# Second-pass image traffic on the sync queue: output stores and image reloads regrouped into bursts

A Trainium2 kernel in raw Bass, reviewed for correctness before it was run.

## The reference

~~~python
import numpy as np
import jax
import jax.numpy as jnp
def _softmax(x, axis=-1):
    return jax.nn.softmax(x, axis=axis)
def _gelu(x):
    return jax.nn.gelu(x, approximate=True)
def _silu(x):
    return jax.nn.silu(x)
def _sigmoid(x):
    return jax.nn.sigmoid(x)
def _layernorm(x, axis=-1, eps=1e-5):
    m = jnp.mean(x, axis=axis, keepdims=True)
    v = jnp.var(x, axis=axis, keepdims=True)
    return (x - m) / jnp.sqrt(v + eps)
def _scatter_add(tgt, idx, src, axis=0):
    return tgt.at[idx].add(src)
def _segment_sum(src, seg, n):
    return jax.ops.segment_sum(src, seg, n)
kernel_name = 'mk_conv_seq_d1_conv_nchw32_8a6eb4'
def setup_inputs(seed: int = 0):
    np.random.seed(seed)
    _w = jnp.asarray
    def _rec_inputs():
        import jax
        import jax.numpy as jnp
        _gk = jax.random.key(seed)
        x = -7.109e-05 + 0.9999 * jax.random.normal(jax.random.fold_in(_gk, 1), (8, 32, 512, 512), jnp.float32)
        return x
    x = _rec_inputs()
    def _L0_conv_setup():
        import jax, jax.numpy as jnp
        import numpy as np
        from jax import lax
        _H = np.array([0.11154074335008017, 0.4946238903983854, 0.7511339080215775, 0.3152503517092432, -0.22626469396516913, -0.12976686756709563, 0.09750160558707936, 0.02752286553001629, -0.031582039318031156, 0.0005538422009938016, 0.004777257511010651, -0.00107730108499558])
        _L = 12
        _RLO = _H
        _RHI = _H[::-1].copy()
        _RHI[1::2] *= -1.0
        _ANA = np.stack([_RLO, _RHI])
        _SYN = np.stack([_RLO[::-1], _RHI[::-1]])
        _LEVEL = 4
        def _afb1d(x, axis):
            x = jnp.moveaxis(x, axis, -1)
            N = x.shape[-1]
            out = (N + _L - 1) // 2
            p = 2 * (out - 1) - N + _L
            pad = [(0, 0)] * (x.ndim - 1) + [(p // 2, (p + 1) // 2)]
            xp = jnp.pad(x, pad, mode='symmetric')
            lead = xp.shape[:-1]
            xf = xp.reshape(-1, 1, xp.shape[-1])
            k = jnp.asarray(_ANA, x.dtype)[:, None, :]
            y = lax.conv_general_dilated(xf, k, (2,), 'VALID', dimension_numbers=('NCH', 'OIH', 'NCH'))
            y = y.reshape(*lead, 2, out)
            lo = jnp.moveaxis(y[..., 0, :], -1, axis)
            hi = jnp.moveaxis(y[..., 1, :], -1, axis)
            return (lo, hi)
        def _sfb1d(lo, hi, axis):
            lo = jnp.moveaxis(lo, axis, -1)
            hi = jnp.moveaxis(hi, axis, -1)
            lead = lo.shape[:-1]
            N = lo.shape[-1]
            xf = jnp.stack([lo.reshape(-1, N), hi.reshape(-1, N)], axis=1)
            k = jnp.asarray(_SYN, lo.dtype)[None, :, :]
            y = lax.conv_general_dilated(xf, k, (1,), [(1, 1)], lhs_dilation=(2,), dimension_numbers=('NCH', 'OIH', 'NCH'))
            y = y[:, 0].reshape(*lead, 2 * N + 2 - _L)
            return jnp.moveaxis(y, -1, axis)
        def _dwt2(x, J):
            ll, yh = (x, [])
            for _ in range(J):
                lo, hi = _afb1d(ll, -1)
                ll, lh = _afb1d(lo, -2)
                hl, hh = _afb1d(hi, -2)
                yh.append(jnp.stack([lh, hl, hh], axis=2))
            return (ll, yh)
        def _idwt2(yl, yh):
            ll = yl
            for h in yh[::-1]:
                if ll.shape[-2] > h.shape[-2]:
                    ll = ll[..., :-1, :]
                if ll.shape[-1] > h.shape[-1]:
                    ll = ll[..., :-1]
                lo = _sfb1d(ll, h[:, :, 0], -2)
                hi = _sfb1d(h[:, :, 1], h[:, :, 2], -2)
                ll = _sfb1d(lo, hi, -1)
            return ll
        key = jax.random.key(seed)
        k0, k1, k2 = jax.random.split(key, 3)
        B, CIN, COUT, HW = (8, 32, 32, 512)
        HC = 42
        scale = 1.0 / (CIN * COUT)
        x = jax.random.normal(k0, (B, CIN, HW, HW), dtype=jnp.float32)
        w_yl = scale * jax.random.uniform(k1, (CIN, COUT, HC, HC), dtype=jnp.float32)
        w_yh = scale * jax.random.uniform(k2, (CIN, COUT, 3, HC, HC), dtype=jnp.float32)
        return {'x': x, 'w_yl': w_yl, 'w_yh': w_yh}
    _L0_conv_all = _L0_conv_setup()
    _L0_conv_in = {k: v for k, v in _L0_conv_all.items() if k in ('w_yl', 'w_yh', )}
    del _L0_conv_all
    return {
        "x": x,
        "L0_conv_w_yl": _L0_conv_in["w_yl"],
        "L0_conv_w_yh": _L0_conv_in["w_yh"],
    }
def reference(x, L0_conv_w_yl, L0_conv_w_yh):
    import jax
    import jax.numpy as jnp
    def _L0_conv_ref(x, w_yl, w_yh):
        import jax, jax.numpy as jnp
        import numpy as np
        from jax import lax
        _H = np.array([0.11154074335008017, 0.4946238903983854, 0.7511339080215775, 0.3152503517092432, -0.22626469396516913, -0.12976686756709563, 0.09750160558707936, 0.02752286553001629, -0.031582039318031156, 0.0005538422009938016, 0.004777257511010651, -0.00107730108499558])
        _L = 12
        _RLO = _H
        _RHI = _H[::-1].copy()
        _RHI[1::2] *= -1.0
        _ANA = np.stack([_RLO, _RHI])
        _SYN = np.stack([_RLO[::-1], _RHI[::-1]])
        _LEVEL = 4
        def _afb1d(x, axis):
            x = jnp.moveaxis(x, axis, -1)
            N = x.shape[-1]
            out = (N + _L - 1) // 2
            p = 2 * (out - 1) - N + _L
            pad = [(0, 0)] * (x.ndim - 1) + [(p // 2, (p + 1) // 2)]
            xp = jnp.pad(x, pad, mode='symmetric')
            lead = xp.shape[:-1]
            xf = xp.reshape(-1, 1, xp.shape[-1])
            k = jnp.asarray(_ANA, x.dtype)[:, None, :]
            y = lax.conv_general_dilated(xf, k, (2,), 'VALID', dimension_numbers=('NCH', 'OIH', 'NCH'))
            y = y.reshape(*lead, 2, out)
            lo = jnp.moveaxis(y[..., 0, :], -1, axis)
            hi = jnp.moveaxis(y[..., 1, :], -1, axis)
            return (lo, hi)
        def _sfb1d(lo, hi, axis):
            lo = jnp.moveaxis(lo, axis, -1)
            hi = jnp.moveaxis(hi, axis, -1)
            lead = lo.shape[:-1]
            N = lo.shape[-1]
            xf = jnp.stack([lo.reshape(-1, N), hi.reshape(-1, N)], axis=1)
            k = jnp.asarray(_SYN, lo.dtype)[None, :, :]
            y = lax.conv_general_dilated(xf, k, (1,), [(1, 1)], lhs_dilation=(2,), dimension_numbers=('NCH', 'OIH', 'NCH'))
            y = y[:, 0].reshape(*lead, 2 * N + 2 - _L)
            return jnp.moveaxis(y, -1, axis)
        def _dwt2(x, J):
            ll, yh = (x, [])
            for _ in range(J):
                lo, hi = _afb1d(ll, -1)
                ll, lh = _afb1d(lo, -2)
                hl, hh = _afb1d(hi, -2)
                yh.append(jnp.stack([lh, hl, hh], axis=2))
            return (ll, yh)
        def _idwt2(yl, yh):
            ll = yl
            for h in yh[::-1]:
                if ll.shape[-2] > h.shape[-2]:
                    ll = ll[..., :-1, :]
                if ll.shape[-1] > h.shape[-1]:
                    ll = ll[..., :-1]
                lo = _sfb1d(ll, h[:, :, 0], -2)
                hi = _sfb1d(h[:, :, 1], h[:, :, 2], -2)
                ll = _sfb1d(lo, hi, -1)
            return ll
        yl, yh = _dwt2(x, _LEVEL)
        yl_out = jnp.einsum('bixy,ioxy->boxy', yl, w_yl)
        yh_out = yh[:-1] + [jnp.einsum('bicxy,iocxy->bocxy', yh[-1], w_yh)]
        return _idwt2(yl_out, yh_out)
    def _gn(v, G=16, eps=1e-5):
        B_, C_, H_, W_ = v.shape
        g = v.reshape(B_, G, C_ // G, H_, W_)
        m = jnp.mean(g, axis=(2, 3, 4), keepdims=True)
        s = jnp.var(g, axis=(2, 3, 4), keepdims=True)
        return ((g - m) / jnp.sqrt(s + eps)).reshape(v.shape)
    def _ln_c(v, eps=1e-6):
        m = jnp.mean(v, axis=1, keepdims=True)
        s = jnp.var(v, axis=1, keepdims=True)
        return (v - m) / jnp.sqrt(s + eps)
    def _ln_t(v, eps=1e-5):
        m = jnp.mean(v, axis=-1, keepdims=True)
        s = jnp.var(v, axis=-1, keepdims=True)
        return (v - m) / jnp.sqrt(s + eps)
    def _to_tokens(v):
        B_, C_, H_, W_ = v.shape
        return v.reshape(B_, C_, H_ * W_).transpose(0, 2, 1)
    def _from_tokens(t, like):
        B_, C_, H_, W_ = like.shape
        return t.transpose(0, 2, 1).reshape(B_, C_, H_, W_)
    x = _L0_conv_ref(x, L0_conv_w_yl, L0_conv_w_yh)
    return x
_drawn_inputs = setup_inputs
def setup_inputs(seed=0):
    import zlib
    import numpy as np
    out = dict(_drawn_inputs(seed))
    spreads = {}
    factors = {'L0_conv_w_yl': 200.0, 'L0_conv_w_yh': 200.0}
    for name, (base, spread) in spreads.items():
        noise = np.random.default_rng([zlib.crc32(name.encode()), seed]).standard_normal(out[name].shape)
        drawn = base * np.exp(spread * noise) if base else spread * noise
        out[name] = jnp.asarray(drawn.astype(out[name].dtype))
    for name, factor in factors.items():
        out[name] = (out[name] * factor).astype(out[name].dtype)
    return out
~~~

## The kernel before

This version passed the check below.

~~~python
from contextlib import ExitStack
import numpy as np
import concourse.bass as bass
from concourse import mybir
from concourse.alu_op_type import AluOpType as ALU
F32 = mybir.dt.float32
P = 128
BATCH, CHANNELS, SIZE = 8, 32, 512
IMAGES = BATCH * CHANNELS
ROW_RUN = SIZE // P
SEGS = SIZE // P
BANDS, COEFS = 2, 42
ROWS = BANDS * COEFS
NEAR, STEP3, TILE = 25, 16, 32
SLOTS = 8
TURNS = IMAGES // SLOTS
TURNS_BATCH = CHANNELS // SLOTS
GROUP = 4
HALVES = SLOTS // GROUP
Q = 4
LINES = ROWS // Q
STEPS = -(-LINES // 4)
FULL = LINES // 4
U = 14
PARTS = ROWS // U
WBUFS = 3
QB = Q * BATCH
W_CHUNK = U * 4 * CHANNELS
EARLY = 6
LO = np.array([0.11154074335008017, 0.4946238903983854, 0.7511339080215775, 0.3152503517092432,
               -0.22626469396516913, -0.12976686756709563, 0.09750160558707936, 0.02752286553001629,
               -0.031582039318031156, 0.0005538422009938016, 0.004777257511010651, -0.00107730108499558])
TAPS = len(LO)
HI = LO[::-1] * np.where(np.arange(TAPS) % 2, -1.0, 1.0)
LEVELS = 4
def analysis(n, taps):
    out = (n + TAPS - 1) // 2
    pad = (2 * (out - 1) - n + TAPS) // 2
    m = np.zeros((out, n))
    for r in range(out):
        for k in range(TAPS):
            c = 2 * r + k - pad
            c = -1 - c if c < 0 else c
            c = 2 * n - 1 - c if c >= n else c
            m[r, c] += taps[k]
    return m
def synthesis(n, taps):
    m = np.zeros((2 * n + 2 - TAPS, n))
    for s in range(m.shape[0]):
        for r in range(n):
            k = s + TAPS - 2 - 2 * r
            if 0 <= k < TAPS:
                m[s, r] = taps[k]
    return m
def low(levels):
    a, s, sizes = np.eye(SIZE), np.eye(SIZE), [SIZE]
    for _ in range(levels):
        a = analysis(sizes[-1], LO) @ a
        s = s @ synthesis(a.shape[0], LO)[:sizes[-1]]
        sizes.append(a.shape[0])
    return a, s, sizes[-1]
A3H, A4, A3W = 0, 128, 464
SW, SH, EYE, NEG = 592, 1104, 1616, 1744
CONSTS = NEG + 32
def constants():
    a, s, n = low(LEVELS - 1)
    last = np.concatenate([analysis(n, t) for t in (LO, HI)])
    back = np.concatenate([s @ synthesis(COEFS, t)[:n] for t in (LO, HI)], axis=1)
    c = np.zeros((P, CONSTS))
    for g in range(SEGS):
        part = slice(TILE * g, TILE * g + TILE)
        near = slice(STEP3 * g, STEP3 * g + NEAR)
        for r in range(ROW_RUN):
            at = A3H + TILE * r
            c[part, at:at + NEAR] = a[near, P * g + r:P * g + P:ROW_RUN].T
        for m in range(GROUP):
            turned = TILE * ((g + m) % SEGS)
            c[turned:turned + NEAR, A4 + ROWS * m:A4 + ROWS * (m + 1)] = last[:, near].T
        at = A3W + TILE * g
        c[:, at:at + NEAR] = a[near, P * g:P * g + P].T
    c[:ROWS, SW:SW + SIZE] = back.T
    for r in range(ROW_RUN):
        c[:ROWS, SH + P * r:SH + P * r + P] = back[r::ROW_RUN].T
    c[:, EYE:EYE + P] = np.eye(P)
    c[:, NEG:NEG + 32] = -np.tile(np.eye(32), (4, 1))
    return c.astype(np.float32)
def lines(v):
    return 4 if v < FULL else LINES - 4 * FULL
def wavelet_mix_kernel(nc, x, w_full, w_rest, consts, out):
    x_rows = x.rearrange("b i (p r) w -> (b i) p r w", r=ROW_RUN)
    out_rows = out.rearrange("b i (p r) w -> (b i) p r w", r=ROW_RUN)
    with ExitStack() as ctx:
        def sb(name, shape):
            return ctx.enter_context(nc.sbuf_tensor(name, shape, F32))
        def sem(name):
            return ctx.enter_context(nc.semaphore(name))
        def sems(name, n):
            return [sem(f"{name}{i}") for i in range(n)]
        const = sb("const", [P, CONSTS])
        x_sb = sb("x_sb", [P, SLOTS, ROW_RUN, SIZE])
        mix_sb = sb("mix_sb", [P, STEPS, BATCH, 4, ROWS])
        pick = sb("pick", [P, 2, ROWS])
        spread = sb("spread", [P, 2, SIZE])
        IMAGE = ROW_RUN * SIZE
        work = sb("work", [P, EARLY * IMAGE])
        along_h = work[:, 0:GROUP * SIZE].rearrange("p (m w) -> p m w", m=GROUP)
        at = GROUP * SIZE
        turned = work[:, at:at + SEGS * GROUP * ROWS].rearrange("p (k m r) -> p k m r", k=SEGS, m=GROUP)
        at += SEGS * GROUP * ROWS
        third = work[:, at:at + GROUP * ROWS]
        at += GROUP * ROWS
        coef = work[:, at:at + CHANNELS * ROWS].rearrange("p (r i) -> p r i", i=CHANNELS)
        used = at + CHANNELS * ROWS
        free = (EARLY * IMAGE - used) // IMAGE
        early = work[:, :].rearrange("p (a r w) -> p a r w", a=EARLY, r=ROW_RUN)
        early = [early[:, (e - free) % EARLY] for e in range(EARLY)]
        both = sb("both", [P, WBUFS * W_CHUNK + 2 * 4 * U * QB])
        w_sb = both[:, 0:WBUFS * W_CHUNK].rearrange("p (a n) -> p a n", a=WBUFS)
        at = WBUFS * W_CHUNK
        diag = both[:, at:at + 2 * 4 * U * QB].rearrange(
            "p (a l u n) -> p a l u n", a=2, l=4, u=U)
        delta = both[:, 0:2 * CHANNELS * ROWS].rearrange("p (a r) -> p a r", r=ROWS)
        assert 2 * CHANNELS * ROWS <= at
        stage = both[:, at:at + STEPS * Q * ROWS].rearrange("p (v r) -> p v r", v=STEPS)
        ps = ctx.enter_context(nc.psum_tensor("ps", [P, 8, 512], F32))
        const_loaded = sem("const_loaded")
        cleared = sem("cleared")
        diag_cleared = sem("diag_cleared")
        x_loaded = sems("x_loaded", SLOTS)
        h_done = sems("h_done", HALVES)
        h_begun = sem("h_begun")
        h_copied = sem("h_copied")
        t_done = sem("t_done")
        t_copied = sem("t_copied")
        w_done = sem("w_done")
        w_copied = sem("w_copied")
        c_done = sem("c_done")
        c_copied = sem("c_copied")
        m_done = sem("m_done")
        m_copied = sem("m_copied")
        w_loaded = sems("w_loaded", WBUFS)
        low_built = sems("low_built", 2)
        high_built = sems("high_built", 2)
        mixed = sems("mixed", 2)
        mixed_copied = sems("mixed_copied", 2)
        first_staged = sem("first_staged")
        staged = sem("staged")
        d_done = sem("d_done")
        d_copied = sem("d_copied")
        picked = sems("picked", 2)
        s_done = sems("s_done", 2)
        s_copied = sems("s_copied", 2)
        o_done = sems("o_done", 2)
        added = sems("added", 2)
        x_stored = sems("x_stored", SLOTS)
        early_loaded = sems("early_loaded", EARLY)
        early_stored = sem("early_stored")
        block = ctx.enter_context(nc.Block())
        @block.gpsimd
        def _(pool):
            nc.gpsimd.memset(mix_sb[:, FULL], 0.0).then_inc(cleared, 1)
            nc.gpsimd.memset(pick[:], 0.0).then_inc(cleared, 1)
            nc.gpsimd.memset(spread[:], 0.0).then_inc(cleared, 1)
        @block.sync
        def _(sp):
            sp.dma_start(const[:], consts).then_inc(const_loaded, 16)
            for c in range(SLOTS):
                sp.dma_start(x_sb[:, c], x_rows[c]).then_inc(x_loaded[c], 16)
            with sp.Fori(1, TURNS) as t:
                for c in range(SLOTS):
                    if c % GROUP == 0:
                        sp.wait_ge(h_done[c // GROUP], t)
                    sp.dma_start(x_sb[:, c], x_rows[SLOTS * t + c]).then_inc(x_loaded[c], 16)
            def load_w(c, v, weights):
                sp.dma_start(w_sb[:, c % WBUFS, 0:weights.shape[-1]], weights).then_inc(w_loaded[c % WBUFS], 16)
            def weights_used(c, v):
                sp.wait_ge(mixed[c % 2], PARTS // 2 * v + c // 2 + 2)
            def load_early(e):
                sp.dma_start(early[e], x_rows[IMAGES - 2 * SLOTS + e]).then_inc(early_loaded[e], 16)
            for c in range(WBUFS):
                load_w(c, 0, w_full[c])
            for e in range(free):
                load_early(e)
            for c in range(WBUFS, PARTS):
                weights_used(c - WBUFS, 0)
                load_w(c, 0, w_full[c])
                sp.wait_ge(m_done, STEPS * BATCH)
                load_early(free + c - WBUFS)
            with sp.Fori(1, FULL) as v:
                for c in range(PARTS):
                    if c < WBUFS:
                        weights_used(c + PARTS - WBUFS, v - 1)
                    else:
                        weights_used(c - WBUFS, v)
                    load_w(c, v, w_full[PARTS * v + c])
            for e in range(free + WBUFS, EARLY):
                load_early(e)
            for c in range(PARTS):
                if c < WBUFS:
                    weights_used(c + PARTS - WBUFS, FULL - 1)
                else:
                    weights_used(c - WBUFS, FULL)
                load_w(c, FULL, w_rest[c])
            def store(c, t, first):
                sp.wait_ge(added[1], SLOTS * t + c + 2)
                sp.dma_start(out_rows[first + c], x_sb[:, c]).then_inc(x_stored[c], 16)
            def refill(c, t, first):
                sp.wait_ge(x_stored[c], 16 * (t - (c < EARLY)))
                sp.dma_start(x_sb[:, c], x_rows[first + c]).then_inc(x_loaded[c], 16)
            for c in range(SLOTS):
                store(c, 0, IMAGES - SLOTS)
                if 2 <= c < 2 + EARLY:
                    refill(c - 2, 2, IMAGES - 3 * SLOTS)
                elif c >= 2:
                    refill(c - 2, 1, IMAGES - 2 * SLOTS)
            for c in range(SLOTS):
                if c < EARLY:
                    sp.wait_ge(added[1], SLOTS + c + 2)
                    sp.dma_start(out_rows[IMAGES - 2 * SLOTS + c], early[c]).then_inc(early_stored, 16)
                else:
                    store(c, 1, IMAGES - 2 * SLOTS)
                if c < 2:
                    refill(c + SLOTS - 2, 1, IMAGES - 2 * SLOTS)
                elif c >= 2 + EARLY:
                    refill(c - 2, 2, IMAGES - 3 * SLOTS)
            with sp.Fori(2, TURNS - 1) as t:
                first = t * -SLOTS + (IMAGES - SLOTS)
                after = t * -SLOTS + (IMAGES - 2 * SLOTS)
                for c in range(SLOTS):
                    store(c, t, first)
                    if c < 2:
                        refill(c + SLOTS - 2, t, first)
                    else:
                        refill(c - 2, t + 1, after)
            for c in range(SLOTS):
                store(c, TURNS - 1, 0)
                if c < 2:
                    refill(c + SLOTS - 2, TURNS - 1, 0)
            sp.wait_ge(early_stored, 16 * EARLY)
            for c in range(SLOTS):
                sp.wait_ge(x_stored[c], 16 * (TURNS - (c < EARLY)))
        @block.tensor
        def _(pe):
            for a in range(2):
                pe.sem_inc(mixed[a], 1)
                pe.sem_inc(o_done[a], 1)
            pe.wait_ge(const_loaded, 16)
            def h_stage(a, t):
                n = HALVES * t + a
                for m in range(GROUP):
                    pe.wait_ge(x_loaded[GROUP * a + m], 16 * (t + 1))
                pe.wait_ge(h_copied, GROUP * n)
                pe.sem_inc(h_begun, 1)
                for r in range(ROW_RUN):
                    for g in range(SEGS):
                        part = slice(TILE * g, TILE * g + TILE)
                        for m in range(GROUP):
                            to = TILE * ((g + m) % SEGS)
                            last = nc.tensor.matmul(ps[to:to + TILE, m], const[part, A3H + TILE * r:A3H + TILE * r + TILE],
                                                    x_sb[part, GROUP * a + m, r], start=r == 0, stop=r == ROW_RUN - 1)
                last.then_inc(h_done[a], 1)
            def turn_stage(a, t, m):
                n = GROUP * (HALVES * t + a) + m
                pe.wait_ge(h_copied, n + 1)
                if m >= 2:
                    pe.wait_ge(t_copied, n - 1)
                else:
                    pe.wait_ge(t_copied, GROUP * (HALVES * t + a))
                for k in range(SEGS):
                    last = nc.tensor.matmul(ps[:, 4 + m % 2, ROWS * k:ROWS * k + ROWS], along_h[:, m, P * k:P * k + P],
                                            const[:, A4 + ROWS * m:A4 + ROWS * (m + 1)], start=True, stop=True)
                last.then_inc(t_done, 1)
            def w_stage(n, after=None):
                pe.wait_ge(t_copied, GROUP * n + GROUP)
                if after is not None:
                    pe.wait_ge(m_copied, STEPS * after + STEPS)
                for k in range(SEGS):
                    at = A3W + TILE * k
                    last = nc.tensor.matmul(ps[TILE * k:TILE * k + TILE, 6, 0:GROUP * ROWS], const[:, at:at + TILE],
                                            turned[:, k].rearrange("p m r -> p (m r)"), start=True, stop=True)
                last.then_inc(w_done, 1)
            def last_stage(n):
                pe.wait_ge(w_copied, n + 1)
                pe.wait_ge(c_copied, n)
                nc.tensor.matmul(ps[0:ROWS, 7, 0:GROUP * ROWS], const[:, A4:A4 + ROWS], third,
                                 start=True, stop=True).then_inc(c_done, 1)
            def channels_stage(v, b):
                if v == 0:
                    pe.wait_ge(c_copied, CHANNELS // GROUP * (b + 1))
                if v >= 2:
                    pe.wait_ge(m_copied, STEPS * b + v - 1)
                for n in range(lines(v)):
                    h = Q * (4 * v + n)
                    last = nc.tensor.matmul(ps[:, 6 + v % 2, P * n:P * n + ROWS],
                                            coef[0:ROWS, h:h + Q].rearrange("p q i -> p (q i)"),
                                            const[0:ROWS, EYE:EYE + ROWS], start=True, stop=True, is_transpose=True)
                last.then_inc(m_done, 1)
            def turn1(t, first=False, batch=None):
                for a in range(HALVES):
                    n = HALVES * t + a
                    h_stage(a, t)
                    before = not first or a > 0
                    if before:
                        w_stage(n - 1, after=batch if a else None)
                    turn_stage(a, t, 0)
                    if before:
                        last_stage(n - 1)
                    for m in range(1, GROUP):
                        turn_stage(a, t, m)
                        if batch is not None and a == 0:
                            channels_stage(2 * m - 2, batch)
                            channels_stage(2 * m - 1, batch)
            turn1(0, first=True)
            with pe.Fori(1, TURNS_BATCH) as t:
                turn1(t)
            with pe.Fori(1, BATCH) as b:
                turn1(TURNS_BATCH * b, batch=b - 1)
                with pe.Fori(1, TURNS_BATCH) as r:
                    turn1(TURNS_BATCH * b + r)
            w_stage(HALVES * TURNS - 1)
            last_stage(HALVES * TURNS - 1)
            for v in range(STEPS):
                channels_stage(v, BATCH - 1)
            def mix(c, v, n):
                a, wb = c % 2, c % WBUFS
                w = w_sb[:, wb, 0:U * n * CHANNELS].rearrange("p (u l o) -> p u l o", u=U, l=n)
                pe.wait_ge(low_built[a], PARTS // 2 * v + c // 2 + 1)
                pe.wait_ge(high_built[a], PARTS // 2 * v + c // 2 + 1)
                pe.wait_ge(mixed_copied[a], PARTS // 2 * v + c // 2 + 1)
                for l in range(n):
                    nc.tensor.matmul(ps[32 * l:32 * l + 32, a, 0:U * QB], const[:, NEG:NEG + CHANNELS],
                                     diag[:, a, l].rearrange("p u n -> p (u n)"), start=True, stop=False)
                pe.wait_ge(w_loaded[wb], 16 * (PARTS // WBUFS * v + c // WBUFS + 1))
                for u in range(U):
                    for l in range(n):
                        last = nc.tensor.matmul(ps[32 * l:32 * l + 32, a, QB * u:QB * u + QB],
                                                w[:, u, l], diag[:, a, l, u], start=False, stop=u == U - 1)
                last.then_inc(mixed[a], 1)
            with pe.Fori(0, FULL) as v:
                for c in range(PARTS):
                    mix(c, v, 4)
            for c in range(PARTS):
                mix(c, FULL, lines(FULL))
            for a in range(2):
                pe.wait_ge(mixed_copied[a], STEPS * PARTS // 2 + 1)
            def coefs_stage(v, k, first=False):
                if first:
                    pe.wait_ge(first_staged, v + 1)
                else:
                    pe.wait_ge(staged, STEPS * (k - 1) + v + 1)
                if v >= 2:
                    pe.wait_ge(d_copied, STEPS * k + v - 1)
                for q in range(Q):
                    last = nc.tensor.matmul(ps[0:ROWS, 6 + v % 2, P * q:P * q + P],
                                            stage[:, v, ROWS * q:ROWS * (q + 1)], const[:, EYE:EYE + P],
                                            start=True, stop=True, is_transpose=True)
                last.then_inc(d_done, 1)
            def spread_stage(c, t):
                p, n = c % 2, SLOTS // 2 * t + c // 2
                pe.wait_ge(picked[p], n + 1)
                pe.wait_ge(s_copied[p], n + 1)
                nc.tensor.matmul(ps[0:ROWS, p], pick[:, p], const[:, SW:SW + SIZE],
                                 start=True, stop=True).then_inc(s_done[p], 1)
            def out_stage(c, t):
                p, n = c % 2, SLOTS * t + c
                pe.wait_ge(s_copied[p], SLOTS // 2 * t + c // 2 + 2)
                for half in range(2):
                    pe.wait_ge(added[half], n + 1)
                    for k in (2 * half, 2 * half + 1):
                        last = nc.tensor.matmul(ps[:, 2 + k], const[:, SH + P * k:SH + P * k + P], spread[:, p],
                                                start=True, stop=True)
                    last.then_inc(o_done[half], 1)
            def turn2(t, last=False, batch=None):
                for c in range(SLOTS):
                    if c < SLOTS - 1:
                        spread_stage(c + 1, t)
                    elif not last:
                        spread_stage(0, t + 1)
                    out_stage(c, t)
                    if batch is not None and 1 <= c <= 3:
                        coefs_stage(2 * (c - 1), batch)
                        coefs_stage(2 * (c - 1) + 1, batch)
            for v in range(STEPS):
                coefs_stage(v, 0, first=True)
            pe.wait_ge(cleared, 3)
            spread_stage(0, 0)
            with pe.Fori(0, BATCH - 1) as k:
                with pe.Fori(0, TURNS_BATCH - 1) as r:
                    turn2(TURNS_BATCH * k + r)
                turn2(TURNS_BATCH * k + TURNS_BATCH - 1, batch=k + 1)
            with pe.Fori(TURNS - TURNS_BATCH, TURNS - 1) as t:
                turn2(t)
            turn2(TURNS - 1, last=True)
        @block.scalar
        def _(act):
            for a in range(2):
                act.sem_inc(mixed_copied[a], 1)
                act.sem_inc(s_copied[a], 1)
            act.wait_ge(cleared, 3)
            def copy_h(a, t, m):
                act.wait_ge(h_done[a], t + 1)
                nc.scalar.copy(along_h[:, m], ps[:, m]).then_inc(h_copied, 1)
            def copy_c(n):
                i = (GROUP * n) & (CHANNELS - GROUP)
                act.wait_ge(c_done, n + 1)
                nc.scalar.copy(coef[0:ROWS, :, bass.ds(i, GROUP)],
                               ps[0:ROWS, 7, 0:GROUP * ROWS].rearrange("p (m r) -> p r m", m=GROUP),
                               ).then_inc(c_copied, 1)
            def copy_m(v, b):
                n = lines(v)
                act.wait_ge(m_done, STEPS * b + v + 1)
                nc.scalar.copy(mix_sb[:, v, b, 0:n],
                               ps[:, 6 + v % 2, 0:P * n].rearrange("p (l r) -> p l r", l=n)[:, :, 0:ROWS],
                               ).then_inc(m_copied, 1)
            def turn1(t, first=False, batch=None):
                for a in range(HALVES):
                    for m in range(GROUP):
                        copy_h(a, t, m)
                    if not first or a > 0:
                        copy_c(HALVES * t + a - 1)
                    if batch is not None and a == 0:
                        for v in range(STEPS):
                            copy_m(v, batch)
            turn1(0, first=True)
            with act.Fori(1, TURNS_BATCH) as t:
                turn1(t)
            with act.Fori(1, BATCH) as b:
                turn1(TURNS_BATCH * b, batch=b - 1)
                with act.Fori(1, TURNS_BATCH) as r:
                    turn1(TURNS_BATCH * b + r)
            copy_c(HALVES * TURNS - 1)
            for v in range(STEPS):
                copy_m(v, BATCH - 1)
            def build_high(c, v, n):
                a = c % 2
                act.wait_ge(mixed[a], PARTS // 2 * v + c // 2 + 1)
                for q in range(Q - 1, Q):
                    part = slice(32 * q, 32 * q + 32)
                    src = mix_sb[part, v, :, 0:n, U * c:U * c + U].rearrange("p b l u -> p l u b")
                    last = nc.scalar.copy(diag[part, a, 0:n, :, BATCH * q:BATCH * (q + 1)], src)
                last.then_inc(high_built[a], 1)
            def copy_mixed(c, v, n):
                a = c % 2
                act.wait_ge(mixed[a], PARTS // 2 * v + c // 2 + 2)
                nc.scalar.copy(mix_sb[0:32 * n, v, :, :, U * c:U * c + U],
                               ps[0:32 * n, a, 0:U * QB].rearrange("p (u q b) -> p b q u", q=Q, b=BATCH),
                               ).then_inc(mixed_copied[a], 1)
            act.wait_ge(diag_cleared, 1)
            act.wait_ge(m_copied, STEPS * BATCH)
            build_high(0, 0, 4)
            build_high(1, 0, 4)
            with act.Fori(0, FULL - 1) as v:
                for c in range(PARTS):
                    copy_mixed(c, v, 4)
                    build_high((c + 2) % PARTS, v + (c + 2) // PARTS, 4)
            for c in range(PARTS):
                copy_mixed(c, FULL - 1, 4)
                after = FULL - 1 + (c + 2) // PARTS
                build_high((c + 2) % PARTS, after, lines(after))
            for c in range(PARTS):
                copy_mixed(c, FULL, lines(FULL))
                if c + 2 < PARTS:
                    build_high(c + 2, FULL, lines(FULL))
            def copy_stage(v, k):
                nc.scalar.copy(stage[:, v], mix_sb[:, v, BATCH - 1 - k].rearrange("p q r -> p (q r)"),
                               ).then_inc(staged, 1)
            def copy_delta(v, k):
                n, h = lines(v), 4 * Q * v
                act.wait_ge(d_done, STEPS * k + v + 1)
                to = delta[0:ROWS, bass.ds(CHANNELS * (k & 1), CHANNELS), h:h + Q * n]
                of = ps[0:ROWS, 6 + v % 2].rearrange("p (q l o) -> p o l q", q=Q, l=4)[:, :, 0:n]
                nc.scalar.copy(to.rearrange("p o (l q) -> p o l q", q=Q), of).then_inc(d_copied, 1)
            def pick_image(c, t):
                p, n = c % 2, SLOTS // 2 * t + c // 2
                o = CHANNELS * ((t >> 2) & 1) + CHANNELS - SLOTS - SLOTS * (t & 3) + c
                act.wait_ge(s_done[p], n)
                nc.scalar.copy(pick[0:ROWS, p], delta[0:ROWS, o]).then_inc(picked[p], 1)
            def copy_spread(c, t):
                p, n = c % 2, SLOTS // 2 * t + c // 2
                act.wait_ge(s_done[p], n + 1)
                act.wait_ge(o_done[1], SLOTS * t + c)
                nc.scalar.copy(spread[0:ROWS, p], ps[0:ROWS, p]).then_inc(s_copied[p], 1)
            def turn2(t, last=False, batch=None):
                for c in range(SLOTS):
                    if batch is not None and 2 <= c <= 4:
                        copy_delta(2 * (c - 2), batch)
                        copy_delta(2 * (c - 2) + 1, batch)
                    if c < SLOTS - 2:
                        pick_image(c + 2, t)
                    elif not last:
                        if batch is not None and c == SLOTS - 2:
                            act.wait_ge(d_copied, STEPS * (batch + 1))
                        pick_image(c + 2 - SLOTS, t + 1)
                    if c < SLOTS - 1:
                        copy_spread(c + 1, t)
                    elif not last:
                        copy_spread(0, t + 1)
                    if batch is not None and c <= 2:
                        copy_stage(2 * c, batch)
                        copy_stage(2 * c + 1, batch)
            for v in range(STEPS):
                copy_delta(v, 0)
            act.wait_ge(d_copied, STEPS)
            pick_image(0, 0)
            pick_image(1, 0)
            copy_spread(0, 0)
            with act.Fori(0, BATCH - 1) as k:
                with act.Fori(0, TURNS_BATCH - 1) as r:
                    turn2(TURNS_BATCH * k + r)
                turn2(TURNS_BATCH * k + TURNS_BATCH - 1, batch=k + 1)
            with act.Fori(TURNS - TURNS_BATCH, TURNS - 1) as t:
                turn2(t)
            turn2(TURNS - 1, last=True)
        @block.vector
        def _(dve):
            for a in range(2):
                dve.sem_inc(added[a], 1)
            nc.vector.memset(diag[:], 0.0).then_inc(diag_cleared, 1)
            def copy_turned(a, t, m):
                dve.wait_ge(t_done, GROUP * (HALVES * t + a) + m + 1)
                nc.vector.tensor_copy(turned[:, :, m], ps[:, 4 + m % 2, 0:SEGS * ROWS].rearrange("p (k r) -> p k r", k=SEGS),
                                      ).then_inc(t_copied, 1)
            def copy_w(n):
                dve.wait_ge(w_done, n + 1)
                nc.vector.tensor_copy(third, ps[:, 6, 0:GROUP * ROWS]).then_inc(w_copied, 1)
            def turn1(t, first=False):
                for a in range(HALVES):
                    if not first or a > 0:
                        copy_w(HALVES * t + a - 1)
                    for m in range(GROUP):
                        copy_turned(a, t, m)
            turn1(0, first=True)
            with dve.Fori(1, TURNS) as t:
                turn1(t)
            copy_w(HALVES * TURNS - 1)
            def build_low(c, v, n):
                a = c % 2
                dve.wait_ge(mixed[a], PARTS // 2 * v + c // 2 + 1)
                for q in range(Q - 1):
                    part = slice(32 * q, 32 * q + 32)
                    src = mix_sb[part, v, :, 0:n, U * c:U * c + U].rearrange("p b l u -> p l u b")
                    last = nc.vector.tensor_copy(diag[part, a, 0:n, :, BATCH * q:BATCH * (q + 1)], src)
                last.then_inc(low_built[a], 1)
            dve.wait_ge(diag_cleared, 1)
            with dve.Fori(0, FULL) as v:
                dve.wait_ge(m_copied, STEPS * (BATCH - 1) + v + 1)
                for c in range(PARTS):
                    build_low(c, v, 4)
            dve.wait_ge(m_copied, STEPS * BATCH)
            for c in range(PARTS):
                build_low(c, FULL, lines(FULL))
            for a in range(2):
                dve.wait_ge(mixed_copied[a], STEPS * PARTS // 2 + 1)
            for v in range(STEPS):
                nc.vector.tensor_copy(stage[:, v], mix_sb[:, v, BATCH - 1].rearrange("p q r -> p (q r)"),
                                      ).then_inc(first_staged, 1)
            def add(c, t, rows):
                for half in range(2):
                    dve.wait_ge(o_done[half], SLOTS * t + c + 2)
                    part = rows[:, 2 * half:2 * half + 2]
                    nc.vector.tensor_tensor(part, ps[:, 2 + 2 * half:4 + 2 * half], part,
                                            ALU.add).then_inc(added[half], 1)
            for c in range(SLOTS):
                add(c, 0, x_sb[:, c])
            for c in range(SLOTS):
                if c < EARLY:
                    dve.wait_ge(early_loaded[c], 16)
                    add(c, 1, early[c])
                else:
                    dve.wait_ge(x_loaded[c], 16 * (TURNS + 1))
                    add(c, 1, x_sb[:, c])
            with dve.Fori(2, TURNS) as t:
                for c in range(SLOTS):
                    dve.wait_ge(x_loaded[c], 16 * (TURNS + t - (c < EARLY)))
                    add(c, t, x_sb[:, c])
def kernel(x, L0_conv_w_yl, L0_conv_w_yh):
    import concourse.bacc as bacc
    from concourse.bass_utils import run_bass_kernel_spmd
    w = np.concatenate([np.asarray(L0_conv_w_yl)[:, :, None], np.asarray(L0_conv_w_yh)], axis=2)
    w = w.reshape(CHANNELS, CHANNELS, BANDS, BANDS, COEFS, COEFS)
    w = w.transpose(0, 1, 3, 4, 2, 5).reshape(CHANNELS, CHANNELS, LINES, Q, PARTS, U)
    w = w.transpose(2, 4, 3, 0, 5, 1)
    full = w[:4 * FULL].reshape(FULL, 4, PARTS, P, U, CHANNELS).transpose(0, 2, 3, 4, 1, 5)
    full = np.ascontiguousarray(full.reshape(FULL * PARTS, P, U * 4 * CHANNELS))
    rest = np.ascontiguousarray(w[4 * FULL].reshape(PARTS, P, U * CHANNELS))
    arrays = {"x": np.ascontiguousarray(x), "w_full": full, "w_rest": rest, "consts": constants()}
    nc = bacc.Bacc("TRN2", target_bir_lowering=False, num_devices=1,
                   dynamic_dma_scratch_size=1024)
    args = [nc.dram_tensor(k, a.shape, F32, kind="ExternalInput").ap() for k, a in arrays.items()]
    out = nc.dram_tensor("out", (BATCH, CHANNELS, SIZE, SIZE), F32, kind="ExternalOutput").ap()
    wavelet_mix_kernel(nc, *args, out)
    r = run_bass_kernel_spmd(nc, [arrays], core_ids=[0])
    return r.results[0]["out"]
~~~

## The change

In the second pass the sync engine stores each finished image and reloads its slot with an image for a later turn. This version issues four stores in a row and then four reloads, so transfers of one direction run together instead of alternating one by one. The first two turns and the last stay unrolled. Turn 2 is peeled out of the loop because two of its slots were already refilled when the early-buffer turn ended.

~~~diff
--- before.py
+++ after.py
@@ -26,8 +26,9 @@
 WBUFS = 3
 QB = Q * BATCH
 W_CHUNK = U * 4 * CHANNELS
 EARLY = 6
+BURST = 4
 LO = np.array([0.11154074335008017, 0.4946238903983854, 0.7511339080215775, 0.3152503517092432,
                -0.22626469396516913, -0.12976686756709563, 0.09750160558707936, 0.02752286553001629,
                -0.031582039318031156, 0.0005538422009938016, 0.004777257511010651, -0.00107730108499558])
 TAPS = len(LO)
@@ -206,37 +207,48 @@
                 sp.dma_start(out_rows[first + c], x_sb[:, c]).then_inc(x_stored[c], 16)
             def refill(c, t, first):
                 sp.wait_ge(x_stored[c], 16 * (t - (c < EARLY)))
                 sp.dma_start(x_sb[:, c], x_rows[first + c]).then_inc(x_loaded[c], 16)
-            for c in range(SLOTS):
-                store(c, 0, IMAGES - SLOTS)
-                if 2 <= c < 2 + EARLY:
-                    refill(c - 2, 2, IMAGES - 3 * SLOTS)
-                elif c >= 2:
-                    refill(c - 2, 1, IMAGES - 2 * SLOTS)
-            for c in range(SLOTS):
-                if c < EARLY:
-                    sp.wait_ge(added[1], SLOTS + c + 2)
-                    sp.dma_start(out_rows[IMAGES - 2 * SLOTS + c], early[c]).then_inc(early_stored, 16)
-                else:
-                    store(c, 1, IMAGES - 2 * SLOTS)
-                if c < 2:
-                    refill(c + SLOTS - 2, 1, IMAGES - 2 * SLOTS)
-                elif c >= 2 + EARLY:
-                    refill(c - 2, 2, IMAGES - 3 * SLOTS)
-            with sp.Fori(2, TURNS - 1) as t:
+            def reload(c, t):
+                refill(c, t, IMAGES - SLOTS - SLOTS * t)
+            for c in range(0, SLOTS, BURST):
+                for d in range(c, c + BURST):
+                    store(d, 0, IMAGES - SLOTS)
+                for d in range(c - BURST, c):
+                    if d >= 0:
+                        reload(d, 2 if d < EARLY else 1)
+            for c in range(0, SLOTS, BURST):
+                for d in range(c, c + BURST):
+                    if d < EARLY:
+                        sp.wait_ge(added[1], SLOTS + d + 2)
+                        sp.dma_start(out_rows[IMAGES - 2 * SLOTS + d], early[d]).then_inc(early_stored, 16)
+                    else:
+                        store(d, 1, IMAGES - 2 * SLOTS)
+                for d in range(c - BURST, c):
+                    if d < 0:
+                        reload(d + SLOTS, 2 if d + SLOTS < EARLY else 1)
+                    elif d >= EARLY:
+                        reload(d, 2)
+            def turn(t, loaded=()):
                 first = t * -SLOTS + (IMAGES - SLOTS)
                 after = t * -SLOTS + (IMAGES - 2 * SLOTS)
-                for c in range(SLOTS):
-                    store(c, t, first)
-                    if c < 2:
-                        refill(c + SLOTS - 2, t, first)
-                    else:
-                        refill(c - 2, t + 1, after)
-            for c in range(SLOTS):
-                store(c, TURNS - 1, 0)
-                if c < 2:
-                    refill(c + SLOTS - 2, TURNS - 1, 0)
+                for c in range(0, SLOTS, BURST):
+                    for d in range(c, c + BURST):
+                        store(d, t, first)
+                    for d in range(c - BURST, c):
+                        if d >= 0:
+                            refill(d, t + 1, after)
+                        elif d + SLOTS not in loaded:
+                            refill(d + SLOTS, t, first)
+            turn(2, loaded=range(BURST, EARLY))
+            with sp.Fori(3, TURNS - 1) as t:
+                turn(t)
+            for c in range(0, SLOTS, BURST):
+                for d in range(c, c + BURST):
+                    store(d, TURNS - 1, 0)
+                for d in range(c - BURST, c):
+                    if d < 0:
+                        refill(d + SLOTS, TURNS - 1, 0)
             sp.wait_ge(early_stored, 16 * EARLY)
             for c in range(SLOTS):
                 sp.wait_ge(x_stored[c], 16 * (TURNS - (c < EARLY)))
         @block.tensor
~~~

## The check

The check is the build for the chip, then a run in the instruction-level simulator with its race detector on. The run must end, and the outputs must be finite and agree with the reference within bounds. The ways it can end:

A. it passes
B. a data race: two accesses to the same memory (SBUF, PSUM or DRAM) that nothing orders, a PSUM bank conflict among them
C. a semaphore race: a wait that different increments can meet, or an increment or clear that is not ordered with a wait and can change what the wait sees
D. deadlock or hang: instructions wait on each other for ever, whether the build finds the cycle, the simulator stops, or the run times out
E. NaN or inf turns up in an output or on the way
F. wrong values: finite, but they differ from the reference by more than the check allows
G. a read of memory that was never written or still holds another tile's data, or an access out of bounds
H. the build refuses the kernel: no space, an operand or instruction that the hardware rules do not allow, or a check of the builder such as low-precision accumulation
I. the chip stops the program with an error

## The review, before the run

Only the sync engine's second-pass program changes. PE, ScalarE and VectorE keep their waits, so the new order must still supply every count they expect and must not wait on something it issues later.

**Reload sequence per slot.** VectorE waits for `16 * (TURNS + t - (c < EARLY))` on `x_loaded[c]`.
- Slots 0–3 are reloaded for turn 2 in the first burst loop at c=4. `turn(2)` to `turn(30)` then load turns 3 to 31. That is 30 loads on top of 32, giving 62·16; the last wait is 16·(32+31−1) = 62·16.
- Slots 4–5 are reloaded for turn 2 in the second loop at c=0 and skipped in `turn(2)` by `loaded=range(BURST, EARLY)`. The Fori loads turns 3–30 and the tail loads 31. That is again 30.
- Slots 6–7 are reloaded for turn 1 in the second loop, turn 2 in `turn(2)`, turns 3–30 in the Fori and turn 31 in the tail. That is 31, giving 63·16, which is the final wait.

No slot is loaded twice for a turn and none is missed.

**Reload against the store still reading the slot.** `refill` waits `x_stored[c] >= 16 * (t - (c < EARLY))`.
- Slot 0 for turn t+1 waits 16t. Its stores so far are turns 0 and 2..t, which is t stores.
- Slot 4 for turn t waits 16(t−1). Its stores are turns 0 and 2..t−1, which is t−1.
- Slot 6 for turn t waits 16t. Its stores are turns 0..t−1.

Each wait demands every store already issued on that slot, so partial DMA counts cannot satisfy it. The final totals, 31 for slots 0–5 and 32 for slots 6–7, match the closing waits.

**Reload against VectorE.** `store` waits `added[1] >= SLOTS * t + c + 2` before the store. The reload comes later in the same queue, so VectorE's in-place add is ordered before both. At most one load per slot is in flight, because the next needs a store, which needs an add, which needs the previous load.

**Deadlock.** This deserves the least trust, because the lag between a slot's store and its reload is now at least a whole burst.
- In `turn(t)` from turn 3 on, stores 0–3 need adds 0–3, whose loads were issued in the previous turn.
- Loads 4–7 of turn t are then issued. They wait only for stores of turn t−1, already queued.
- Stores 4–7 then need adds 4–7, whose loads have just been issued.
- In the second loop the early stores 0–3 need only early buffers. Reloads 6 and 7 for turn 1 precede `store(6, 1)` and `store(7, 1)`.
- In `turn(2)`, the reloads of 6 and 7 precede their stores.

No wait depends on a later sync instruction. VectorE stalls before slot 4 of each turn from 3 on, since its load is issued only after store 3. That costs time and nothing else.

**Addresses.** `reload` uses `IMAGES - SLOTS - SLOTS * t`: 240 for t=1 and 232 for t=2. `turn(2)` has first=232 and after=224. At t=30, after=0. The tail stores to 0..7. All 256 outputs are written once.

**Early buffers.** Each store waits `SLOTS + d + 2`, as before. `early_stored` reaches 96 and is waited for in full. Nothing rewrites those buffers afterwards.

**Build.** `turn` is called with the Python integer 2 and with the loop value. Its expressions `t + 1`, `t - True` and `t * -SLOTS + k` are of kinds the previous version already used. SBUF layout, tensors and semaphores are unchanged.

**Uninitialised reads, PSUM, numerics.** No compute instruction, bank or dtype changes. Every reloaded slot is fully overwritten before VectorE's `x_loaded` wait passes.

Chances: A 94%, B 1.5%, C 1%, D 1.5%, E 0.2%, F 0.8%, G 0.2%, H 0.6%, I 0.2%.

Forecast: A

## The result

The version passed the check. It also gave the right result on a Trainium2 chip.

## An earlier try

An earlier version of this change failed with a data race:

~~~text
RaceCondition: Single-core race (core 0)
READ(x_sb) without proper synchronization with prior op WRITE(x_sb) that updates x_loaded4 to 544, but this READ only waited on x_loaded4 >= 528. The prior op is SDMA packets on HWDGE queue of SP (qSPDynamicHW) engines 0,1,2,3,4,5,6,7,8,9,10,11,12,13,14,15 (#327 on engine 0).
Prior Instruction I-338 :  SP DMACopy out=[dt.float32@x_sb_set+8192:[[16384, 128], [1, 2048]], R64[SP_bcreg0_lo:SP_bcreg0_hi]] in=[dt.float32@x_set:R[SP_tmp_336][[2048, 128], [1, 2048]], R64[SP_bcreg0_lo:SP_bcreg0_hi]] queue=qSPDynamicHW mode=Copy oob_is_err=True cce_op=AluOpType.bypass single_packet=False ant_dge_precooked=True  update:S[x_loaded4]+=16
Current Instruction I-4017 : DVE TensorTensor wait:S[o_done0]>=R[DVE_tmp_4014] out=[dt.float32@x_sb_set+8192:[[16384, 128], [1, 1024]]] in=[dt.float32@ps_set+1024:[[4096, 128], [1, 1024]], dt.float32@x_sb_set+8192:[[16384, 128], [1, 1024]]] op=AluOpType.add  update:S[added0]++1
~~~

From that version to this one:

~~~diff
--- before.py
+++ after.py
@@ -228,17 +228,20 @@
                         reload(d + SLOTS, 2 if d + SLOTS < EARLY else 1)
                     elif d >= EARLY:
                         reload(d, 2)
-            with sp.Fori(2, TURNS - 1) as t:
+            def turn(t, loaded=()):
                 first = t * -SLOTS + (IMAGES - SLOTS)
                 after = t * -SLOTS + (IMAGES - 2 * SLOTS)
                 for c in range(0, SLOTS, BURST):
                     for d in range(c, c + BURST):
                         store(d, t, first)
                     for d in range(c - BURST, c):
-                        if d < 0:
+                        if d >= 0:
+                            refill(d, t + 1, after)
+                        elif d + SLOTS not in loaded:
                             refill(d + SLOTS, t, first)
-                        else:
-                            refill(d, t + 1, after)
+            turn(2, loaded=range(BURST, EARLY))
+            with sp.Fori(3, TURNS - 1) as t:
+                turn(t)
             for c in range(0, SLOTS, BURST):
                 for d in range(c, c + BURST):
                     store(d, TURNS - 1, 0)
~~~

## Which parts matter

Each of these was run through the same check:

- the change without its part at lines 210 to 238 (from `for c in range(SLOTS):`) of the kernel before: passed the check

## Why

The change rests on one count per slot: each image load into slot c adds 16 to `x_loaded[c]`, and before it adds in place to a reloaded slot VectorE waits for that count to reach a computed total.

**Slots 4 and 5 at turn 2.** The first pass makes 32 loads per slot, so `x_loaded[4]` stands at 512. The second burst loop at c=0 runs `reload(d + SLOTS, 2 if d + SLOTS < EARLY else 1)`, which loads slots 4 and 5 for turn 2. The count is now 528. VectorE waits `16 * (TURNS + t - (c < EARLY))`, which at t=2 is 16·33 = 528. `turn(2, loaded=range(BURST, EARLY))` must therefore not load these two slots again.

The earlier try shows what happens if it does. Its loop began at `sp.Fori(2, TURNS - 1)` and ran `refill(d + SLOTS, t, first)` for all four slots. At t=2 that refill of slot 4 waits only `x_stored[4] >= 16`, which the turn-0 store already meets. A second load of the same image goes out and takes the count to 544, while VectorE may already be reading and writing the slot. The tool says so: "updates x_loaded4 to 544, but this READ only waited on x_loaded4 >= 528". The offset 8192 in elements is 4 · 2048, which is slot 4. By the counts, the excess of 16 would have stayed for every later turn.

The step between the versions peels turn 2, adds the skip and starts the loop at 3. It changes nothing else in behaviour. Failing before it and passing after it places the cause there.

**Totals.** Slots 0–3 get loads for turns 2 to 31, and slots 4–5 the same, 30 each. With the first 32 that is 62 loads, and the last wait is 16·(32+31−1) = 16·62. Slots 6–7 get turns 1 to 31, 63 loads, against a last wait of 16·63.

**Load against the store still reading the slot.** `sp.wait_ge(x_stored[c], 16 * (t - (c < EARLY)))` asks for every store issued so far on that slot. Slot 0 for turn 3 waits 32, after stores for turns 0 and 2. Slot 6 for turn 2 waits 32, after stores for turns 0 and 1. The Trainium skill's page on DMA says that sharing a queue is no substitute for waiting on the earlier DMA's completion semaphore, that nothing orders DMAs across the 16 engines, and that only the full increment means the data has landed. This wait orders the reload after the store.

**Progress.** Within each of turns 3 to 30 the code order on the sync engine is stores 0–3, loads 4–7, stores 4–7, then loads 0–3 for the next turn. Stores 4–7 wait for `added[1]`. Those adds wait for loads 4–7, which stand earlier in the same queue. Loads 4–7 wait only for stores of earlier turns. No sync wait needs a later sync instruction.

**Small slips, not run.** With `loaded=range(BURST, SLOTS)`, slots 6 and 7 would miss turn 2. VectorE would wait for 544 on `x_loaded[6]` with 528 reached, and `store(6, 2)`, which waits for that add, stands before the next load of slot 6, so both would stop. With turn number 1 in place of 2 for slots 4 and 5, the store wait would be 0, so no wait would hold the load behind the turn-0 store, and the image would be the wrong one.

**What is not settled.** The run without lines 210 to 238 leaves essentially the previous order, so its pass says little about the bursts. No run shows whether the bursts save time. Other values of `BURST` were not run, and the literal `range(BURST, EARLY)` fits the layout with `BURST` 4 and `EARLY` 6.

## On a chip

The pass leaves open how store and load packets interleave and finish on the real DMA engines; the Trainium skill's DMA page says one queue does not order a later DMA after an earlier one's writes, and the code here relies on its full-count waits. The version did give the right result on a Trainium2 chip, but nothing shown gives its speed there.

## The review in hindsight

The forecast was right. The deciding step was the load count: "Slots 4–5 are reloaded for turn 2 in the second loop at c=0 and skipped in `turn(2)`". That is the spot where the earlier try raced, and the per-slot totals of 62 and 63 agree with it.

Two points remain. The review gave "the least trust" to deadlock, and its deadlock argument was right; the fault of the earlier try was a load issued twice across the boundary from unrolled code to loop.

It also wrote "VectorE stalls before slot 4 of each turn from 3 on", as if that were the only place. `refill(d, t + 1, after)` for slots 0–3 comes after stores 4–7, so by code order slot 0 of each turn from 3 on has its load issued just as late. This affects time only, and it was not measured.

## What to carry to other kernels

When loads or stores are regrouped, list for each buffer which turn every load serves, across the unrolled head, the loop and the tail, and compare the count after each load with the consumer's wait for that turn, up to the last. A load repeated at the boundary need not change which data arrives: it puts the count ahead, so a wait for the intended count can pass while a write is still in flight, as the earlier try did with 544 against 528. If the head has already done part of the first trip's work, check that the first trip leaves that part out, for example by peeling that trip and skipping the part there.
